# A change to a kernel

A Trainium2 kernel in raw Bass. Each change is traced through the code before it is run; then its result is given, and at the end why.

## The inputs

From the reference program:

~~~python
kernel_name = 'mk_perceiver_d2_seqx_r8_e801e3'
~~~

The reference program's inputs, by name, type and shape:

~~~text
x: float32 [1, 64, 128]
ctx_1024: float32 [1, 6272, 128]
L0_xattn_W: float32 [128, 128]
L0_xattn_b: float32 [128]
L0_attn_Wq: float32 [128, 128]
L0_attn_Wk: float32 [128, 128]
L0_attn_Wv: float32 [128, 128]
L0_attn_Wo: float32 [128, 128]
L0_attn_Wg1: float32 [128, 8]
L0_attn_Wg2: float32 [8, 128]
L0_attn_ln_w: float32 [128]
L0_attn_ln_b: float32 [128]
L0_ffn_attn_mask: bool [512, 512]
L0_ffn_Wg: float32 [128, 16]
L0_ffn_Wq: float32 [16, 128, 64]
L0_ffn_bq: float32 [16, 64]
L0_ffn_Wkv: float32 [16, 128, 128]
L0_ffn_bkv: float32 [16, 128]
L0_ffn_Wo: float32 [16, 64, 128]
L0_ffn_bo: float32 [128]
L0_ffn_ln_g: float32 [128]
L0_ffn_ln_b: float32 [128]
L1_xattn_qkv_w: float32 [384, 128]
L1_xattn_qkv_b: float32 [384]
L1_xattn_sa_out_w: float32 [128, 128]
L1_xattn_sa_out_b: float32 [128]
L1_xattn_in_proj_w: float32 [384, 128]
L1_xattn_in_proj_b: float32 [384]
L1_xattn_mha_out_w: float32 [128, 128]
L1_xattn_mha_out_b: float32 [128]
L1_xattn_lin1_w: float32 [512, 128]
L1_xattn_lin1_b: float32 [512]
L1_xattn_lin2_w: float32 [128, 512]
L1_xattn_lin2_b: float32 [128]
L1_xattn_ln1_g: float32 [128]
L1_xattn_ln1_b: float32 [128]
L1_xattn_ln2_g: float32 [128]
L1_xattn_ln2_b: float32 [128]
L1_xattn_ln3_g: float32 [128]
L1_xattn_ln3_b: float32 [128]
L1_attn_rms_w: float32 [128]
L1_attn_in_W: float32 [128, 512]
L1_attn_in_b: float32 [512]
L1_attn_conv_w: float32 [256, 4]
L1_attn_conv_b: float32 [256]
L1_attn_A_log: float32 [256, 16]
L1_attn_dbc_W: float32 [256, 48]
L1_attn_dbc_b: float32 [48]
L1_attn_dup_W: float32 [16, 256]
L1_attn_dup_b: float32 [256]
L1_attn_out_W: float32 [256, 128]
L1_attn_out_b: float32 [128]
L1_ffn_W_exp: float32 [128, 512]
L1_ffn_b_exp: float32 [512]
L1_ffn_up_weights: float32 [9, 256, 2, 2]
L1_ffn_up_bias: float32 [512]
L1_ffn_down_weights: float32 [9, 256, 2, 2]
L1_ffn_W_con: float32 [512, 128]
L1_ffn_b_con: float32 [128]
L1_ffn_down_bias: float32 [128]
~~~

## The kernel

This version passes the check below. Parts that the changes do not touch are left out, as marked.

~~~python
from contextlib import ExitStack
import numpy as np
import concourse.bass as bass
from concourse import mybir
T = 64
D = 128
M = 6272
TILES = M // D
CHUNK = 4
CHUNKS = -(-TILES // CHUNK)
HALF0 = 25
HALF1 = TILES - HALF0
H0, HD0 = 16, 8
H1, HD1 = 8, 16
PAIRS = H1 // 2
N = 16
DI = 256
FF = 512
FB = FF // D
STAGES = 9
LO = 5
RING = 4
EPS = 1e-5
RMS_EPS = 1e-6
FIRST = [("W0", D), ("ident", D), ("b0", 1), ("swap", D), ("pair_sum", D), ("stack", T), ("W0T", D)]
KV = [("WvT", D)]
MATS = [("Wq", D), ("Wk", D), ("Wv", D), ("Wg1", HD0), ("Wo", D), ("rotT", D), ("cosT", T), ("sinT", T),
# ... lines 28 to 30 left out
LATE = [("lin1T", FF), ("lin1_b", FB), ("lin2T", FB * D), ("rms_w", 1), ("in_W", 2 * DI), ("in_b", 4),
        ("conv_w", 8), ("conv_b", 2), ("A_log", 2 * N), ("dbc_W", 2 * 48), ("dup_b", 2), ("out_W", 2 * D),
        ("up_bias", FB)]
BFLY = [("exp", FF), ("conT", FF)]
PACKS = {"first": FIRST, "kv": KV, "mats": MATS, "late": LATE, "bfly": BFLY}
ROWS = ["b0", "sa_out_b", "mha_out_b", "lin2_b", "out_b", "b_con", "down_bias"]
WIDE = ["ffn_g", "ffn_b", "ln1_g", "ln1_b", "ln2_g", "ln2_b", "ln3_g", "ln3_b"]
SMALL = [("Wg2", D), ("dup_W", 2 * D), ("dt_b", 1), ("bc_b", 1), ("own", N), ("onesB", D), ("onesC", D),
         ("b_exp", 32), ("coef_lo", LO * 2 * 32), ("coef_hi", (STAGES - LO) * 2 * 16)]
def offsets(entries):
    at, out = 0, {}
    for name, width in entries:
        out[name] = (at, at + width)
        at += width
    return out, at
def build(nc, x_in, ctxT_in, ctxN_in, first_in, kv_in, mats_in, late_in, bfly_in, rows_in, wide_in, small_in, coef_in, out):
    f32 = mybir.dt.float32
    ACT = mybir.ActivationFunctionType
    ALU = mybir.AluOpType
    X = mybir.AxisListType.X
    ctx = ExitStack()
    with ctx:
        sems = {}
        def sem(name):
            if name not in sems:
                sems[name] = ctx.enter_context(nc.semaphore(name))
            return sems[name]
        def sb(name, *shape):
            return ctx.enter_context(nc.sbuf_tensor(name, list(shape), f32))
# ... lines 60 to 64 left out
        small = sb("p_small", 32, small_w)
        def of(p, name, lo=0, hi=None):
            a, b = place[p][name]
            return pack[p][:, a + lo:(a + hi if hi is not None else b)]
        def sm(name, rows):
            a, b = small_at[name]
            return small[0:rows, a:b]
        rows = sb("rows", 1, len(ROWS) * D)
        def row(name):
            i = ROWS.index(name)
            return rows[0:1, i * D:(i + 1) * D]
        wide = sb("wide", T, len(WIDE) * D)
        def wd(name):
            i = WIDE.index(name)
            return wide[:, i * D:(i + 1) * D]
        ident = of("first", "ident")
        ctxT = sb("ctxT", D, M)
        V = sb("V", D, TILES, D)
        scoresA = sb("scoresA", D, M)
        big = sb("big", D, M)
        ctxN = big[:, :].rearrange("p (t c) -> p t c", c=D)
        scores = [scoresA, big]
        pT = sb("pT", D, 4, CHUNK * D)
        coefs = sb("coefs", D, RING, 2, FF)
        x = sb("x", T, D)
        half_power = sb("half_power", T, 1)
        ones = sb("ones", 1, T)
        LN = 12
        stats, mv = sb("stats", T, 6 * LN), sb("mv", T, 2 * LN)
        var_eps, rstd = sb("var_eps", T, LN), sb("rstd", T, LN)
        norm = sb("norm", T, LN * D)
        def nm(i):
            return norm[:, i * D:(i + 1) * D]
        x1, x2, x3, x4, x5, x6 = (sb(f"x{i}", T, D) for i in range(1, 7))
        used = [0]
        def after(_name, parts, *shape):
            n = int(np.prod(shape))
            flat = V[0:parts].rearrange("p t c -> p (t c)")[:, used[0]:used[0] + n]
            used[0] += n
            assert used[0] <= M
            if len(shape) == 1:
                return flat
            names = "abc"[:len(shape)]
            return flat.rearrange(f"p ({' '.join(names)}) -> p {' '.join(names)}", **dict(zip(names, shape)))
# ... lines 109 to 119 left out
        gated, yT = sb("gated", T, D), sb("yT", D, T)
        x2b, zg, tgtT, vT, t1, z6T = sb("x2b", T, D), sb("zg", T, D), sb("tgtT", D, T), sb("vT", D, T), sb("t1", T, D), sb("z6T", D, T)
        xg, x_q, q_all = sb("xg", T, D), sb("x_q", T, D), sb("q_all", D, T)
        q_wide = sb("q_wide", D, H1, T)
        qk1 = sb("qk1", D, H1, T)
        cp1 = sb("cp1", D, PAIRS)
        max1, sum1 = sb("max1", D, PAIRS, 16), sb("sum1", D, PAIRS, 16)
        nmax1, l1, rl1 = sb("nmax1", D, PAIRS), sb("l1", D, PAIRS), sb("rl1", D, PAIRS)
        oS, ca, caT = sb("oS", D, 2, D), sb("ca", T, D), sb("caT", D, T)
        t2, z7T, x7g, x7, hT, t3, z8g, x3b = after("t2", T, D), after("z7T", D, T), after("x7g", T, D), after("x7", T, D), after("hT", D, FB, T), after("t3", T, D), after("z8g", T, D), sb("x3b", T, D)
        sq, msum, rms_h, hmT = after("sq", T, D), after("msum", T, 1), after("rms_h", T, D), after("hmT", D, T)
        pad = sb("pad", D, 2, T + 3)
        xc, tanh_xc, xs2 = after("xc", D, 2, T), after("tanh_xc", D, 2, T), after("xs2", D, 2, T)
        gT, tanh_g, gs2 = after("gT", D, 2, T), after("tanh_g", D, 2, T), after("gs2", D, 2, T)
# ... lines 134 to 143 left out
        partner = sb("partner", D, FF)
        wup, wdn = hidden["up"][STAGES % 2], after("wdn", D, FB, D)
        b_lo, b_hi = [sm("b_exp", 16), sb("b_lo", 16, 32)[:]], [sb("b_hiA", 32, 16)[:], sb("b_hiB", 32, 16)[:]]
        b_partner = sb("b_partner", 32, 32)
        beff = after("beff", D, FB)
        PS = ctx.enter_context(nc.psum_tensor("PS", [D, 8, 512], f32))
        S_BANKS, T_BANKS, O_BANKS, F_BANKS = (0, 1), (2, 3), (4, 7), (5, 6)
        def width(c):
            return min(CHUNK, TILES - CHUNK * c) * D
        STEPS = [("up", k) for k in range(STAGES)] + [("dn", k) for k in reversed(range(STAGES))]
        def by_scalar(g, c):
            return c % 2 == 1 and g < PAIRS - 1
        def ctxT_pieces(j):
            a = HALF0 * D
            return (1024 * j, min(1024 * j + 1024, a)), (a + 1024 * j, min(a + 1024 * j + 1024, M))
        def ctxN_pieces(j):
            return (8 * j, min(8 * j + 8, HALF0)), (HALF0 + 8 * j, min(HALF0 + 8 * j + 8, TILES))
        block = ctx.enter_context(nc.Block())
        @block.sync
        def _(sp):
            sp.dma_start(x[:], x_in).then_inc(sem("x_in"), 16)
            sp.dma_start(pack["first"][:], first_in).then_inc(sem("first_in"), 16)
            for j in range(4):
                for lo, hi in ctxT_pieces(j):
                    if lo < hi:
                        sp.dma_start(ctxT[:, lo:hi], ctxT_in[:, lo:hi]).then_inc(sem(f"ctxT_in{j}"), 16)
            for j in range(4):
                for lo, hi in ctxN_pieces(j):
                    if lo < hi:
                        sp.dma_start(ctxN[:, lo:hi, :], ctxN_in[:, lo:hi, :]).then_inc(sem(f"ctxN_in{j}"), 16)
                if j == 2:
                    sp.dma_start(rows[:], rows_in).then_inc(sem("rows_in"), 16)
                    sp.dma_start(pack["kv"][:], kv_in).then_inc(sem("kv_in"), 16)
            sp.dma_start(pack["mats"][:], mats_in).then_inc(sem("mats_in"), 16)
            sp.dma_start(small[:], small_in).then_inc(sem("small_in"), 16)
            sp.dma_start(pack["bfly"][:], bfly_in).then_inc(sem("bfly_in"), 16)
            sp.dma_start(wide[:], wide_in).then_inc(sem("wide_in"), 16)
            sp.dma_start(pack["late"][:], late_in).then_inc(sem("late_in"), 16)
            for i in range(2 * STAGES):
                if i >= RING:
                    sp.wait_ge(sem("coefs_used"), i - RING + 1)
                sp.dma_start(coefs[:, i % RING, :, :].rearrange("p j f -> p (j f)"), coef_in[i:i + 1, :].to_broadcast([D, 2 * FF])).then_inc(sem(f"coefs_in{i % RING}"), 16)
            sp.wait_ge(sem("x6"), 1)
            sp.dma_start(out, x6[:]).then_inc(sem("stored"), 16)
# ... lines 188 to 190 left out
            def rsqrt(i):
                pool.wait_ge(sem("var_ready"), i + 1)
                pool.tensor_tensor(rstd[:, i:i + 1], var_eps[:, i:i + 1], half_power[:], ALU.pow).then_inc(sem("rstd_ready"), 1)
            steps = [0]
            def link(ins):
                steps[0] += 1
                ins.then_inc(sem("pool_step"), 1)
                pool.wait_ge(sem("pool_step"), steps[0])
            def butterfly(dst, src, t, coef, stride):
                def half(ap, h):
                    return ap.rearrange("p (n h s) -> p n h s", h=2, s=stride)[:, :, h, :]
                for h in range(2):
                    link(pool.tensor_tensor(half(t, h), half(src, 1 - h), half(coef[:, 1, :], h), ALU.mult))
                link(pool.tensor_tensor(dst, src, coef[:, 0, :], ALU.mult))
                link(pool.tensor_tensor(dst, dst, t, ALU.add))
            stages = iter(enumerate(STEPS))
            def stage(n=1):
                for _ in range(n):
                    i, (which, k) = next(stages)
                    bufs, m = hidden[which], i % STAGES
                    pool.wait_ge(sem(f"coefs_in{i % RING}"), 16 * (i // RING + 1))
                    butterfly(bufs[(m + 1) % 2], bufs[m % 2], partner[:], coefs[:, i % RING], 1 << k)
                    pool.sem_inc(sem("coefs_used"), 1)
# ... lines 214 to 258 left out
        def _(act):
            A = act.activation
            fills = iter(range(CHUNKS))
            def fill(n=1):
                for _ in range(n):
                    c = next(fills)
                    act.wait_ge(sem("fill"), c + 1)
                    A(V[:, c * CHUNK:c * CHUNK + width(c) // D, :], PS[:, F_BANKS[c % 2], 0:width(c)].rearrange("p (t c) -> p t c", c=D),
                      ACT.Copy).then_inc(sem("fill_out"), 1)
            act.wait_ge(sem("nmax0"), 1)
            for j in range(7):
                P, w = (D, 512) if j < 6 else (T, D)
                s = scoresA[0:P, 512 * j:512 * j + w]
                A(s, s, ACT.Exp, bias=nmax0[0:P], accum_out=lsum[0:P, j:j + 1]).then_inc(sem("exp0"), 1)
            act.wait_ge(sem("nmaxM"), 1)
            A(w0[:], nmax0[:], ACT.Exp, scale=-1.0, bias=nmaxM[:]).then_inc(sem("w0"), 1)
            fill(1)
            act.wait_ge(sem("qkT"), 1)
            A(tanh_qk[:], PS[:, 0, 0:2 * T].rearrange("p (a n) -> p a n", a=2), ACT.Tanh, scale=0.5).then_inc(sem("tanh_qk"), 1)
            act.wait_ge(sem("g1"), 1)
            A(g1T[:], PS[0:HD0, 1, 0:T], ACT.Copy).then_inc(sem("g1T"), 1)
            act.wait_ge(sem("v0"), 1)
            act.wait_ge(sem("v_zero"), 1)
            for h in range(2):
                P = slice(T * h, T * h + T)
                A(v_halves[P, h, :], PS[P, 2, T * h:T * h + T], ACT.Copy).then_inc(sem("v_halves"), 1)
            act.wait_ge(sem("gate"), 1)
            A(tanh_gate[:], PS[0:T, 7, 256:256 + D], ACT.Tanh, scale=0.5).then_inc(sem("tanh_gate"), 1)
            fill(10)
            act.wait_ge(sem("v1"), 1)
            A(vT[:], PS[:, 1, 0:T], ACT.Identity, bias=of("mats", "sa_bv")).then_inc(sem("vT"), 1)
            fill(2)
            act.wait_ge(sem("late_in"), 16)
            A(expA[:].rearrange("p b n -> p (b n)"), of("late", "A_log"), ACT.Exp).then_inc(sem("expA"), 1)
            act.wait_ge(sem("b_turned"), 1)
            A(b_hi[0], PS[0:32, 7, 384:400], ACT.Copy).then_inc(sem("b_hi"), 1)
            def turned(g, c):
                n = g * CHUNKS + c
                act.wait_ge(sem("turned"), n + 1)
                if n >= 4:
                    act.wait_ge(sem("pv"), n - 3)
                A(pT[:, n % 4, 0:width(c)], PS[:, T_BANKS[n % 2], 0:width(c)], ACT.Copy).then_inc(sem("pT_act"), 1)
            for g in range(PAIRS):
                act.wait_ge(sem("nmax1"), g + 1)
                for c in range(CHUNKS + 2):
                    if c < CHUNKS:
                        s = scores[g % 2][:, 512 * c:512 * c + width(c)]
                        A(s, s, ACT.Exp, bias=nmax1[:, g:g + 1], accum_out=sum1[:, g, c:c + 1]).then_inc(sem("exp1"), 1)
                    if c >= 2 and by_scalar(g, c - 2):
                        turned(g, c - 2)
            act.wait_ge(sem("dn_turned"), 1)
            A(wdn[:, :, :], PS[:, 7, :].rearrange("p (b c) -> p b c", b=FB), ACT.Copy).then_inc(sem("wdn"), 1)
            act.wait_ge(sem("lin1_b"), 1)
            for b in (2, 3):
                A(hT[:, b, :], PS[:, 1, T * (b - 2):T * (b - 1)], ACT.Relu, bias=of("late", "lin1_b", b, b + 1)).then_inc(sem("h_act"), 1)
            act.wait_ge(sem("gate1"), 1)
            for b in range(2):
                A(gT[:, b, :], PS[:, 1, T * b:T * b + T], ACT.Identity, bias=of("late", "in_b", 2 + b, 3 + b)).then_inc(sem("gT"), 1)
            act.wait_ge(sem("gT"), 2)
            A(tanh_g[:], gT[:], ACT.Tanh, scale=0.5).then_inc(sem("tanh_g"), 1)
            act.wait_ge(sem("xc"), 1)
            A(tanh_xc[:], xc[:], ACT.Tanh, scale=0.5).then_inc(sem("tanh_xc"), 1)
            act.wait_ge(sem("dt_low"), 1)
            A(dtT[:], PS[0:N, 2, 0:T], ACT.Identity, scale=0.5, bias=sm("dt_b", N)).then_inc(sem("dtT"), 1)
            act.wait_ge(sem("zneg"), 1)
            A(ez[:], zneg[:], ACT.Exp).then_inc(sem("ez"), 1)
            act.wait_ge(sem("ez"), 1)
            A(lz[:], ez[:], ACT.Ln, bias=1.0).then_inc(sem("lz"), 1)
            for b in range(2):
                act.wait_ge(sem("dA"), b + 1)
                A(decay[:, b, :, 1:T], dA[:, b, :, 1:T], ACT.Exp, scale=-1.0).then_inc(sem("decay"), 1)
            act.wait_ge(sem("beff"), 1)
            act.wait_ge(sem("h6"), 1)
            for b in range(FB):
                A(gl6[:, b, :], PS[:, 0, T * b:T * b + T], ACT.Gelu, bias=beff[:, b:b + 1]).then_inc(sem("gelu"), 1)
        @block.vector
        def _(dve):
            steps = [0]
            def link(ins):
                steps[0] += 1
                ins.then_inc(sem("dve_step"), 1)
                dve.wait_ge(sem("dve_step"), steps[0])
            norms = [0]
            def layer_norm(src, eps=EPS):
                i = norms[0]
                norms[0] += 1
                link(dve.bn_stats(stats[:, 6 * i:6 * i + 6], src))
                link(dve.bn_aggr(mv[:, 2 * i:2 * i + 2], stats[:, 6 * i:6 * i + 6]))
                dve.tensor_scalar(var_eps[:, i:i + 1], mv[:, 2 * i + 1:2 * i + 2], eps, None, ALU.add).then_inc(sem("var_ready"), 1)
                dve.wait_ge(sem("rstd_ready"), i + 1)
                dve.tensor_scalar(nm(i), src, mv[:, 2 * i:2 * i + 1], rstd[:, i:i + 1], ALU.subtract, ALU.mult).then_inc(sem("normed"), 1)
            dve.memset(scoresA[T:D, 3072:3200], 0.0).then_inc(sem("scores_tail"), 1)
            dve.memset(cmax[T:D, 6:7], -3.0e38).then_inc(sem("cmax_tail"), 1)
            dve.memset(lsum[T:D, 6:7], 0.0).then_inc(sem("lsum_tail"), 1)
            dve.memset(v_halves[:], 0.0).then_inc(sem("v_zero"), 1)
            dve.memset(pad[:, :, 0:3], 0.0).then_inc(sem("pad_zero"), 1)
            dve.wait_ge(sem("x_in"), 16)
            layer_norm(x[:])
            dve.wait_ge(sem("norm_turned"), 1)
            dve.tensor_copy(xnT[:], PS[:, 7, 0:T].unsqueeze(1).to_broadcast([D, 2, T])).then_inc(sem("norm_columns"), 1)
            dve.wait_ge(sem("qW"), 1)
            dve.tensor_copy(qWT[:], PS[:, 7, 64:64 + T]).then_inc(sem("qWT"), 1)
            link(dve.tensor_copy(cp[:], PS[:, 7, 128:129]))
            for j in range(7):
                P, w = (D, 512) if j < 6 else (T, D)
                dve.wait_ge(sem("s0"), j + 1)
                dve.tensor_scalar(scoresA[0:P, 512 * j:512 * j + w], PS[0:P, S_BANKS[j % 2], 0:w], cp[0:P], None,
                                  ALU.add, ALU.max, accum_out=cmax[0:P, j:j + 1]).then_inc(sem("s0_out"), 1)
            dve.wait_ge(sem("s0_out"), 7)
            dve.wait_ge(sem("cmax_tail"), 1)
            dve.tensor_reduce(nmax0[:], cmax[:, 0:7], X, ALU.max, negate=True).then_inc(sem("nmax0"), 1)
            dve.wait_ge(sem("nmax_other"), 1)
            dve.tensor_tensor(nmaxM[:], PS[:, 7, 130:131], nmax0[:], ALU.min).then_inc(sem("nmaxM"), 1)
            for c in range(7):
                w = 512 if c < 6 else D
                dve.wait_ge(sem("turned0"), c + 1)
                if c >= 3:
                    dve.wait_ge(sem("pv0"), c - 2)
                dve.tensor_copy(pT[:, c % 3, 0:w], PS[:, T_BANKS[c % 2], 0:w]).then_inc(sem("pT0"), 1)
            dve.wait_ge(sem("exp0"), 7)
            dve.wait_ge(sem("lsum_tail"), 1)
# ... lines 380 to 385 left out
            dve.wait_ge(sem("pv0"), 7)
            dve.tensor_scalar(o_sc[:], PS[:, 4, 0:D], fac[:], None, ALU.mult).then_inc(sem("o_sc"), 1)
            dve.wait_ge(sem("att"), 1)
            dve.tensor_copy(attT[:], PS[:, 7, 192:192 + T]).then_inc(sem("attT"), 1)
# ... lines 390 to 397 left out
            link(dve.tensor_tensor(s2cos[:], s2[:], of("mats", "cosT").unsqueeze(1).to_broadcast([D, 2, T]), ALU.mult))
            dve.wait_ge(sem("rotated"), 1)
            link(dve.tensor_tensor(s2sin[:], PS[:, 3, 0:2 * T].rearrange("p (a n) -> p a n", a=2), of("mats", "sinT").unsqueeze(1).to_broadcast([D, 2, T]), ALU.mult))
# ... lines 401 to 403 left out
                                  of("mats", "head", 8 * h, 8 * h + 8).unsqueeze(2).to_broadcast([D, 8, T]), ALU.mult).then_inc(sem("q_heads"), 1)
            dve.wait_ge(sem("energy"), 1)
            dve.tensor_tensor(energy[:, :, :], PS[:, 0, :].rearrange("p (h n) -> p h n", h=8),
                              of("mats", "causal").unsqueeze(1).to_broadcast([D, 8, T]), ALU.mult).then_inc(sem("masked"), 1)
            dve.wait_ge(sem("tanh_gate"), 1)
            dve.wait_ge(sem("lin_att"), 1)
            link(dve.scalar_tensor_tensor(gated[:], tanh_gate[:], 1.0, PS[0:T, 1, 128:128 + D], ALU.add, ALU.mult))
            layer_norm(gated[:])
            dve.wait_ge(sem("norm_turned"), 3)
            dve.tensor_scalar(yT[:], PS[:, 4, 64:64 + T], of("mats", "ln_w"), of("mats", "ln_b"), ALU.mult, ALU.add).then_inc(sem("norm_columns"), 1)
            dve.wait_ge(sem("attn_out"), 1)
            dve.tensor_tensor(x2[:], PS[0:T, 4, 128:128 + D], x1[:], ALU.add).then_inc(sem("x2"), 1)
# ... lines 416 to 429 left out
            dve.wait_ge(sem("norm_turned"), 5)
            dve.tensor_scalar(z6T[:], PS[:, 0, 64:64 + T], of("mats", "ln1_g"), of("mats", "ln1_b"), ALU.mult, ALU.add).then_inc(sem("norm_columns"), 1)
            dve.wait_ge(sem("q1"), 1)
            for p in range(2):
                dve.tensor_scalar(q_wide[:, p, :], PS[:, 4, 256:256 + T], of("mats", "bq"), of("mats", "head1", p, p + 1), ALU.add, ALU.mult).then_inc(sem("q_wide"), 1)
            link(dve.tensor_scalar(q_all[:], PS[:, 4, 256:256 + T], of("mats", "bq"), None, ALU.add))
            dve.tensor_tensor(q_wide[:, 2:H1, :], q_all[:].unsqueeze(1).to_broadcast([D, H1 - 2, T]),
                              of("mats", "head1", 2, H1).unsqueeze(2).to_broadcast([D, H1 - 2, T]), ALU.mult).then_inc(sem("q_wide"), 1)
            for h in range(2):
                dve.wait_ge(sem("qk1"), h + 1)
                cols = slice(0, 2) if h == 0 else slice(2, H1)
                dve.tensor_copy(qk1[:, cols, :], PS[:, 2 + h, 0:(2 if h == 0 else 6) * T].rearrange("p (h n) -> p h n", n=T)).then_inc(sem("qk1_out"), 1)
                dve.tensor_copy(cp1[:, 0:1] if h == 0 else cp1[:, 1:PAIRS], PS[:, 2 + h, 480:481] if h == 0 else PS[:, 2 + h, 481:484]).then_inc(sem("cp1"), 1)
            dve.wait_ge(sem("cp1"), 2)
            def turned(g, c):
                n = g * CHUNKS + c
                dve.wait_ge(sem("turned"), n + 1)
                if n >= 4:
                    dve.wait_ge(sem("pv"), n - 3)
                dve.tensor_copy(pT[:, n % 4, 0:width(c)], PS[:, T_BANKS[n % 2], 0:width(c)]).then_inc(sem("pT_dve"), 1)
            def finish(g):
                dve.wait_ge(sem("exp1"), (g + 1) * CHUNKS)
                link(dve.reduce_sum(l1[:, g:g + 1], sum1[:, g, 0:CHUNKS], X))
                link(dve.reciprocal(rl1[:, g:g + 1], l1[:, g:g + 1]))
                dve.wait_ge(sem("pv"), (g + 1) * CHUNKS)
                if g >= 2:
                    dve.wait_ge(sem("heads"), g - 1)
                dve.tensor_copy(oS[:, g % 2, :], PS[:, O_BANKS[g % 2], 0:D]).then_inc(sem("oS"), 1)
                dve.wait_ge(sem("heads"), g + 1)
                for p in range(2):
                    P = slice(T * p, T * p + T)
                    dve.tensor_scalar(ca[:, 32 * g + HD1 * p:32 * g + HD1 * p + HD1], PS[P, 5, HD1 * p:HD1 * p + HD1],
                                      rl1[P, g:g + 1], None, ALU.mult).then_inc(sem("ca"), 1)
            for g in range(PAIRS + 1):
                for c in range(CHUNKS + 1):
                    if g < PAIRS and c < CHUNKS:
                        n = g * CHUNKS + c
                        dve.wait_ge(sem("s1"), n + 1)
                        if g >= 2 and c == 0:
                            dve.wait_ge(sem("turned"), (g - 1) * CHUNKS)
                        dve.tensor_scalar(scores[g % 2][:, 512 * c:512 * c + width(c)], PS[:, S_BANKS[n % 2], 0:width(c)], cp1[:, g:g + 1], None,
                                          ALU.add, ALU.max, accum_out=max1[:, g, c:c + 1]).then_inc(sem("s1_out"), 1)
                    if g >= 1 and c >= 1 and not by_scalar(g - 1, c - 1):
                        turned(g - 1, c - 1)
                if g < PAIRS:
                    dve.wait_ge(sem("s1_out"), (g + 1) * CHUNKS)
                    dve.tensor_reduce(nmax1[:, g:g + 1], max1[:, g, 0:CHUNKS], X, ALU.max, negate=True).then_inc(sem("nmax1"), 1)
                if g >= 1:
                    finish(g - 1)
            dve.wait_ge(sem("caT"), 1)
            dve.tensor_scalar(caT[:], PS[:, 0, 0:T], of("mats", "bv"), None, ALU.add).then_inc(sem("caT_out"), 1)
            dve.wait_ge(sem("mha"), 1)
            dve.wait_ge(sem("x_q"), 1)
            link(dve.tensor_tensor(t2[:], PS[0:T, 1, 256:256 + D], x_q[:], ALU.add))
            layer_norm(t2[:])
            dve.wait_ge(sem("late_in"), 16)
            dve.wait_ge(sem("b_columns"), 1)
            dve.tensor_tensor(beff[:], PS[:, 6, 0:FB], of("late", "up_bias"), ALU.add).then_inc(sem("beff"), 1)
            dve.wait_ge(sem("norm_turned"), 6)
            dve.tensor_scalar(z7T[:], PS[:, 2, 0:T], of("mats", "ln2_g"), of("mats", "ln2_b"), ALU.mult, ALU.add).then_inc(sem("norm_columns"), 1)
            dve.wait_ge(sem("lin1_a"), 1)
            for b in (0, 1):
                dve.tensor_scalar(hT[:, b, :], PS[:, 0, T * b:T * b + T], of("late", "lin1_b", b, b + 1), 0.0, ALU.add, ALU.max).then_inc(sem("h_dve"), 1)
            dve.wait_ge(sem("ff"), 1)
            dve.wait_ge(sem("x7"), 1)
# ... lines 495 to 505 left out
            dve.wait_ge(sem("rstd_ready"), 11)
            dve.tensor_scalar(rms_h[:], nm(9), rstd[:, 10:11], None, ALU.mult).then_inc(sem("rms_h"), 1)
            dve.wait_ge(sem("rmsT"), 1)
            dve.tensor_scalar(hmT[:], PS[:, 2, 256:256 + T], of("late", "rms_w"), None, ALU.mult).then_inc(sem("hmT"), 1)
            dve.wait_ge(sem("x_in1"), 1)
            dve.wait_ge(sem("pad_zero"), 1)
            for b in range(2):
                dve.tensor_scalar(pad[:, b, 3:3 + T], PS[:, 0, T * b:T * b + T], of("late", "in_b", b, b + 1), None, ALU.add).then_inc(sem("pad"), 1)
            dve.wait_ge(sem("pad"), 2)
            for k in range(4):
# ... lines 516 to 518 left out
                        ins = dve.tensor_scalar(xc[:, b, :], pad[:, b, 0:T], w, of("late", "conv_b", b, b + 1), ALU.mult, ALU.add)
# ... lines 520 to 535 left out
                dve.tensor_scalar(z[:, b, :], PS[:, 4, T * b:T * b + T], of("late", "dup_b", b, b + 1), None, ALU.add).then_inc(sem("z"), 1)
# ... lines 537 to 567 left out
        def _(pe):
            mm = pe.matmul
            def turn(out_, in_):
                return pe.transpose(out_, in_, ident[0:T, 0:T])
# ... lines 572 to 639 left out
            mm(PS[:, 0, T:2 * T], of("mats", "Wk"), xn1T[:, 0, :], start=True, stop=True).then_inc(sem("qkT"), 1)
            mm(PS[0:HD0, 1, 0:T], of("mats", "Wg1"), xn1T[:, 0, :], start=True, stop=True).then_inc(sem("g1"), 1)
            mm(PS[:, 2, 0:D], xn1T[:].rearrange("p a n -> p (a n)"), of("mats", "Wv"), start=True, stop=True).then_inc(sem("v0"), 1)
            pe.wait_ge(sem("s2"), 1)
            mm(PS[:, 3, 0:2 * T], of("mats", "rotT"), s2[:].rearrange("p a n -> p (a n)"), start=True, stop=True).then_inc(sem("rotated"), 1)
# ... lines 645 to 663 left out
            pe.wait_ge(sem("norm_columns"), 3)
            mm(PS[0:T, 4, 128:128 + D], yT[:], of("mats", "Wo"), start=True, stop=True).then_inc(sem("attn_out"), 1)
            fill(6)
            pe.wait_ge(sem("normed"), 6)
            turn(PS[:, 0, 0:T], nm(5)).then_inc(sem("norm_turned"), 1)
            pe.wait_ge(sem("norm_columns"), 4)
            mm(PS[:, 1, 0:T], of("mats", "saWvT"), tgtT[:], start=True, stop=True).then_inc(sem("v1"), 1)
            mm(PS[0:T, 2, 128:128 + D], ones[:], row("sa_out_b"), start=True, stop=False)
            pe.wait_ge(sem("vT"), 1)
            mm(PS[0:T, 2, 128:128 + D], vT[:], of("mats", "sa_outT"), start=False, stop=True).then_inc(sem("sa"), 1)
            fill(2)
            pe.wait_ge(sem("normed"), 7)
            turn(PS[:, 0, 64:64 + T], nm(6)).then_inc(sem("norm_turned"), 1)
            pe.wait_ge(sem("norm_columns"), 5)
            mm(PS[:, 4, 256:256 + T], of("mats", "WqT"), z6T[:], start=True, stop=True).then_inc(sem("q1"), 1)
            qw = q_wide[:].rearrange("p h n -> p (h n)")
            pe.wait_ge(sem("q_wide"), 2)
            mm(PS[:, 2, 0:2 * T], of("mats", "Wk1"), qw[:, 0:2 * T], start=True, stop=True)
            mm(PS[:, 2, 480:481], qw[:, 0:2 * T], of("mats", "bk"), start=True, stop=True).then_inc(sem("qk1"), 1)
            pe.wait_ge(sem("q_wide"), 3)
            mm(PS[:, 3, 0:6 * T], of("mats", "Wk1"), qw[:, 2 * T:], start=True, stop=True)
            for g in range(1, PAIRS):
                ins = mm(PS[:, 3, 480 + g:481 + g], qw[:, 2 * T * g:2 * T * g + 2 * T], of("mats", "bk"), start=True, stop=True)
            ins.then_inc(sem("qk1"), 1)
            pe.wait_ge(sem("qk1_out"), 1)
            def score(g, c):
                n = g * CHUNKS + c
                if n == CHUNKS:
                    pe.wait_ge(sem("qk1_out"), 2)
                if n >= 2:
                    pe.wait_ge(sem("s1_out"), n - 1)
                mm(PS[:, S_BANKS[n % 2], 0:width(c)], qk1[:, 2 * g:2 * g + 2, :].rearrange("p a n -> p (a n)"), ctxT[:, 512 * c:512 * c + width(c)],
                   start=True, stop=True).then_inc(sem("s1"), 1)
            def turn_weights(g, c):
                n = g * CHUNKS + c
                pe.wait_ge(sem("exp1"), n + 1)
                if n >= 2:
                    m = n - 2
                    even, odd = taken(m)
                    if not by_scalar(m // CHUNKS, m % CHUNKS):
                        pe.wait_ge(sem("pT_dve"), even)
                    else:
                        pe.wait_ge(sem("pT_act"), odd)
                for t in range(width(c) // D):
                    a = 512 * c + D * t
                    ins = pe.transpose(PS[:, T_BANKS[n % 2], D * t:D * t + D], scores[g % 2][:, a:a + D], ident)
                ins.then_inc(sem("turned"), 1)
            def taken(n):
                odd = sum(by_scalar(*divmod(i, CHUNKS)) for i in range(n + 1))
                return n + 1 - odd, odd
            def apply_weights(g, c):
                n = g * CHUNKS + c
                even, odd = taken(n)
                if not by_scalar(g, c):
                    pe.wait_ge(sem("pT_dve"), even)
                else:
                    pe.wait_ge(sem("pT_act"), odd)
                if g >= 2 and c == 0:
                    pe.wait_ge(sem("oS"), g - 1)
                for t in range(width(c) // D):
                    tile = CHUNK * c + t
                    ins = mm(PS[32 * t:32 * t + 32, O_BANKS[g % 2], 0:D], V[:, tile, 32 * g:32 * g + 32], pT[:, n % 4, D * t:D * t + D],
                             start=(c == 0), stop=(tile + CHUNK >= TILES))
                ins.then_inc(sem("pv"), 1)
            def heads(g):
                pe.wait_ge(sem("oS"), g + 1)
                if g:
                    pe.wait_ge(sem("ca"), 2 * g)
                mm(PS[:, 5, 0:32], oS[:, g % 2, :], of("mats", "sumsel"), start=True, stop=True).then_inc(sem("heads"), 1)
            pe.wait_ge(sem("b_lo"), 1)
            pe.transpose(PS[0:32, 7, 384:400], b_lo[LO % 2], ident[0:16, 0:16]).then_inc(sem("b_turned"), 1)
            pe.wait_ge(sem("fill_out"), CHUNKS)
            for g in range(PAIRS + 1):
                for c in range(CHUNKS + 2):
                    if g < PAIRS and c < CHUNKS:
                        score(g, c)
                    if g >= 1 and c < CHUNKS:
                        turn_weights(g - 1, c)
                    if g >= 1 and c >= 2:
                        apply_weights(g - 1, c - 2)
                if g >= 1:
                    heads(g - 1)
            pe.wait_ge(sem("ca"), 2 * PAIRS)
            turn(PS[:, 0, 0:T], ca[:]).then_inc(sem("caT"), 1)
            mm(PS[0:T, 1, 256:256 + D], ones[:], row("mha_out_b"), start=True, stop=False)
            pe.wait_ge(sem("caT_out"), 1)
            mm(PS[0:T, 1, 256:256 + D], caT[:], of("mats", "mha_outT"), start=False, stop=True).then_inc(sem("mha"), 1)
            pe.wait_ge(sem("b_up"), 1)
            b_up = b_hi[(STAGES - LO) % 2]
# ... lines 753 to 763 left out
            for b in (2, 3, 0, 1):
                ins = mm(PS[:, b // 2, T * (b % 2):T * (b % 2) + T], of("late", "lin1T", D * b, D * b + D), z7T[:], start=True, stop=True)
                if b % 2:
                    ins.then_inc(sem("lin1_b" if b == 3 else "lin1_a"), 1)
            mm(PS[0:T, 2, 128:128 + D], ones[:], row("lin2_b"), start=True, stop=False)
            pe.wait_ge(sem("h_act"), 2)
# ... lines 770 to 776 left out
            for b in range(4):
                ins = mm(PS[:, b // 2, T * (b % 2):T * (b % 2) + T], of("late", "in_W", D * b, D * b + D), hmT[:], start=True, stop=True)
                if b % 2:
                    ins.then_inc(sem("x_in1" if b == 1 else "gate1"), 1)
            pe.wait_ge(sem("xs2"), 1)
            dbc = of("late", "dbc_W").rearrange("p (b j) -> p b j", b=2)
# ... lines 783 to 818 left out
def shape_constants():
    eye = np.eye(D, dtype=np.float32)
    c = {"ident": eye, "swap": np.roll(eye, T, axis=0)}
    c["pair_sum"] = np.tile(np.eye(T, dtype=np.float32), (2, 2))
    c["stack"] = np.tile(np.eye(T, dtype=np.float32), (2, 1))
    inv = 1.0 / np.float32(10000.0) ** (np.arange(0, HD0, 2, dtype=np.float32) / np.float32(HD0))
    ang = np.arange(T, dtype=np.float32)[:, None] * inv[None, :].astype(np.float32)
    c["cosT"] = np.tile(np.cos(ang).T, (2 * H0, 1))
    c["sinT"] = np.tile(np.sin(ang).T, (2 * H0, 1))
# ... lines 828 to 835 left out
    c["sumsel"] = np.tile(np.eye(32, dtype=np.float32), (4, 1))
# ... lines 837 to 841 left out
def stage_weights(w, turned):
    f = np.arange(FF)
    out = np.empty((STAGES, 2, FF), w.dtype)
    for k in range(STAGES):
        s = 1 << k
        pair, second = (f // (2 * s)) * s + f % s, (f // s) % 2
        out[k, 0] = w[k, pair, second, second]
        i, j = (1 - second, second) if turned else (second, 1 - second)
        out[k, 1] = w[k, pair, i, j]
    return out
def kernel(**inputs):
# ... lines 853 to 856 left out
    def col(v):
        return v.reshape(-1, D).T
    def blocks(w):
        return w.reshape(-1, D, w.shape[1]).transpose(1, 0, 2).reshape(D, -1)
# ... lines 861 to 903 left out
    aps = {k: nc.dram_tensor(k, v.shape, mybir.dt.from_np(v.dtype), kind="ExternalInput").ap() for k, v in arrays.items()}
    out = nc.dram_tensor("out", (T, D), mybir.dt.float32, kind="ExternalOutput").ap()
# ... lines 906 to 909 left out
~~~

## The check

Each version is built for the chip and then run in the instruction-level simulator with its race detector on. The run must end, and the outputs must be finite and agree with the reference within bounds. A version can fail by a data race, a semaphore race, a deadlock, NaN or inf, wrong values, a read of memory that it has not written, or a refusal by the build. The simulator fills memory that was never written with NaN and refuses most reads of bytes that still belong to an earlier tile.

## Change 1, to the kernel above

~~~diff
--- before.py
+++ after.py
@@ -13,6 +13,9 @@
 H0, HD0 = 16, 8
 H1, HD1 = 8, 16
 PAIRS = H1 // 2
+HV = HD1 + 1
+STEPS1 = PAIRS * CHUNKS
+LAG = CHUNKS + 2
 N = 16
 DI = 256
 FF = 512
@@ -79,12 +82,13 @@
             return wide[:, i * D:(i + 1) * D]
         ident = of("first", "ident")
         ctxT = sb("ctxT", D, M)
-        V = sb("V", D, TILES, D)
+        V = sb("V", D, TILES * H1 * HV + 16)
+        v_parts = V[:, 0:TILES * H1 * HV].rearrange("p (t h d) -> p t h d", h=H1, d=HV)
         scoresA = sb("scoresA", D, M)
         big = sb("big", D, M)
         ctxN = big[:, :].rearrange("p (t c) -> p t c", c=D)
         scores = [scoresA, big]
-        pT = sb("pT", D, 4, CHUNK * D)
+        pT = sb("pT", D, 3, CHUNK * D)
         coefs = sb("coefs", D, RING, 2, FF)
         x = sb("x", T, D)
         half_power = sb("half_power", T, 1)
@@ -99,7 +103,7 @@
         used = [0]
         def after(_name, parts, *shape):
             n = int(np.prod(shape))
-            flat = V[0:parts].rearrange("p t c -> p (t c)")[:, used[0]:used[0] + n]
+            flat = V[0:parts, used[0]:used[0] + n]
             used[0] += n
             assert used[0] <= M
             if len(shape) == 1:
@@ -123,8 +127,10 @@
         q_wide = sb("q_wide", D, H1, T)
         qk1 = sb("qk1", D, H1, T)
         cp1 = sb("cp1", D, PAIRS)
-        max1, sum1 = sb("max1", D, PAIRS, 16), sb("sum1", D, PAIRS, 16)
-        nmax1, l1, rl1 = sb("nmax1", D, PAIRS), sb("l1", D, PAIRS), sb("rl1", D, PAIRS)
+        run_max = sb("run_max", D, 2, CHUNK, D)
+        tile_max = sb("tile_max", D, D)
+        max1, minus1, rl1 = (sb(n, D, PAIRS) for n in ("max1", "minus1", "rl1"))
+        shift_cols, shift = sb("shift_cols", D, D), sb("shift", D, 2, D)
         oS, ca, caT = sb("oS", D, 2, D), sb("ca", T, D), sb("caT", D, T)
         t2, z7T, x7g, x7, hT, t3, z8g, x3b = after("t2", T, D), after("z7T", D, T), after("x7g", T, D), after("x7", T, D), after("hT", D, FB, T), after("t3", T, D), after("z8g", T, D), sb("x3b", T, D)
         sq, msum, rms_h, hmT = after("sq", T, D), after("msum", T, 1), after("rms_h", T, D), after("hmT", D, T)
@@ -147,12 +153,13 @@
         b_partner = sb("b_partner", 32, 32)
         beff = after("beff", D, FB)
         PS = ctx.enter_context(nc.psum_tensor("PS", [D, 8, 512], f32))
-        S_BANKS, T_BANKS, O_BANKS, F_BANKS = (0, 1), (2, 3), (4, 7), (5, 6)
+        S_BANKS, T_BANKS, O_BANKS, F_BANKS = (0, 1, 6, 2), (2, 3), (4, 7), (5, 6)
         def width(c):
             return min(CHUNK, TILES - CHUNK * c) * D
         STEPS = [("up", k) for k in range(STAGES)] + [("dn", k) for k in reversed(range(STAGES))]
-        def by_scalar(g, c):
-            return c % 2 == 1 and g < PAIRS - 1
+        def chunk1(n):
+            g, c = divmod(n, CHUNKS)
+            return scores[g % 2][:, 512 * c:512 * c + width(c)]
         def ctxT_pieces(j):
             a = HALF0 * D
             return (1024 * j, min(1024 * j + 1024, a)), (a + 1024 * j, min(a + 1024 * j + 1024, M))
@@ -263,7 +270,7 @@
                 for _ in range(n):
                     c = next(fills)
                     act.wait_ge(sem("fill"), c + 1)
-                    A(V[:, c * CHUNK:c * CHUNK + width(c) // D, :], PS[:, F_BANKS[c % 2], 0:width(c)].rearrange("p (t c) -> p t c", c=D),
+                    A(v_parts[:, c * CHUNK:c * CHUNK + width(c) // D, :, 0:HD1], PS[:, F_BANKS[c % 2], 0:width(c)].rearrange("p (t h d) -> p t h d", h=H1, d=HD1),
                       ACT.Copy).then_inc(sem("fill_out"), 1)
             act.wait_ge(sem("nmax0"), 1)
             for j in range(7):
@@ -292,20 +299,15 @@
             A(expA[:].rearrange("p b n -> p (b n)"), of("late", "A_log"), ACT.Exp).then_inc(sem("expA"), 1)
             act.wait_ge(sem("b_turned"), 1)
             A(b_hi[0], PS[0:32, 7, 384:400], ACT.Copy).then_inc(sem("b_hi"), 1)
-            def turned(g, c):
-                n = g * CHUNKS + c
-                act.wait_ge(sem("turned"), n + 1)
-                if n >= 4:
-                    act.wait_ge(sem("pv"), n - 3)
-                A(pT[:, n % 4, 0:width(c)], PS[:, T_BANKS[n % 2], 0:width(c)], ACT.Copy).then_inc(sem("pT_act"), 1)
-            for g in range(PAIRS):
-                act.wait_ge(sem("nmax1"), g + 1)
-                for c in range(CHUNKS + 2):
-                    if c < CHUNKS:
-                        s = scores[g % 2][:, 512 * c:512 * c + width(c)]
-                        A(s, s, ACT.Exp, bias=nmax1[:, g:g + 1], accum_out=sum1[:, g, c:c + 1]).then_inc(sem("exp1"), 1)
-                    if c >= 2 and by_scalar(g, c - 2):
-                        turned(g, c - 2)
+            for n in range(STEPS1 + LAG):
+                if n < STEPS1:
+                    act.wait_ge(sem("s1"), n + 1)
+                    if n >= 2 * CHUNKS:
+                        act.wait_ge(sem("pv"), n - 2 * CHUNKS + 1)
+                    A(chunk1(n), PS[:, S_BANKS[n % 4], 0:width(n % CHUNKS)], ACT.Copy).then_inc(sem("s1_out"), 1)
+                if n >= LAG:
+                    act.wait_ge(sem("shifted"), n - LAG + 1)
+                    A(chunk1(n - LAG), chunk1(n - LAG), ACT.Exp).then_inc(sem("exp1"), 1)
             act.wait_ge(sem("dn_turned"), 1)
             A(wdn[:, :, :], PS[:, 7, :].rearrange("p (b c) -> p b c", b=FB), ACT.Copy).then_inc(sem("wdn"), 1)
             act.wait_ge(sem("lin1_b"), 1)
@@ -347,6 +349,8 @@
                 dve.tensor_scalar(var_eps[:, i:i + 1], mv[:, 2 * i + 1:2 * i + 2], eps, None, ALU.add).then_inc(sem("var_ready"), 1)
                 dve.wait_ge(sem("rstd_ready"), i + 1)
                 dve.tensor_scalar(nm(i), src, mv[:, 2 * i:2 * i + 1], rstd[:, i:i + 1], ALU.subtract, ALU.mult).then_inc(sem("normed"), 1)
+            dve.memset(v_parts[:, :, :, HD1:HV], 1.0).then_inc(sem("v_ones"), 1)
+            dve.memset(V[:, TILES * H1 * HV:], 0.0).then_inc(sem("v_ones"), 1)
             dve.memset(scoresA[T:D, 3072:3200], 0.0).then_inc(sem("scores_tail"), 1)
             dve.memset(cmax[T:D, 6:7], -3.0e38).then_inc(sem("cmax_tail"), 1)
             dve.memset(lsum[T:D, 6:7], 0.0).then_inc(sem("lsum_tail"), 1)
@@ -441,41 +445,47 @@
                 dve.tensor_copy(qk1[:, cols, :], PS[:, 2 + h, 0:(2 if h == 0 else 6) * T].rearrange("p (h n) -> p h n", n=T)).then_inc(sem("qk1_out"), 1)
                 dve.tensor_copy(cp1[:, 0:1] if h == 0 else cp1[:, 1:PAIRS], PS[:, 2 + h, 480:481] if h == 0 else PS[:, 2 + h, 481:484]).then_inc(sem("cp1"), 1)
             dve.wait_ge(sem("cp1"), 2)
-            def turned(g, c):
-                n = g * CHUNKS + c
-                dve.wait_ge(sem("turned"), n + 1)
-                if n >= 4:
-                    dve.wait_ge(sem("pv"), n - 3)
-                dve.tensor_copy(pT[:, n % 4, 0:width(c)], PS[:, T_BANKS[n % 2], 0:width(c)]).then_inc(sem("pT_dve"), 1)
-            def finish(g):
-                dve.wait_ge(sem("exp1"), (g + 1) * CHUNKS)
-                link(dve.reduce_sum(l1[:, g:g + 1], sum1[:, g, 0:CHUNKS], X))
-                link(dve.reciprocal(rl1[:, g:g + 1], l1[:, g:g + 1]))
-                dve.wait_ge(sem("pv"), (g + 1) * CHUNKS)
-                if g >= 2:
-                    dve.wait_ge(sem("heads"), g - 1)
-                dve.tensor_copy(oS[:, g % 2, :], PS[:, O_BANKS[g % 2], 0:D]).then_inc(sem("oS"), 1)
-                dve.wait_ge(sem("heads"), g + 1)
-                for p in range(2):
-                    P = slice(T * p, T * p + T)
-                    dve.tensor_scalar(ca[:, 32 * g + HD1 * p:32 * g + HD1 * p + HD1], PS[P, 5, HD1 * p:HD1 * p + HD1],
-                                      rl1[P, g:g + 1], None, ALU.mult).then_inc(sem("ca"), 1)
-            for g in range(PAIRS + 1):
-                for c in range(CHUNKS + 1):
-                    if g < PAIRS and c < CHUNKS:
-                        n = g * CHUNKS + c
-                        dve.wait_ge(sem("s1"), n + 1)
-                        if g >= 2 and c == 0:
-                            dve.wait_ge(sem("turned"), (g - 1) * CHUNKS)
-                        dve.tensor_scalar(scores[g % 2][:, 512 * c:512 * c + width(c)], PS[:, S_BANKS[n % 2], 0:width(c)], cp1[:, g:g + 1], None,
-                                          ALU.add, ALU.max, accum_out=max1[:, g, c:c + 1]).then_inc(sem("s1_out"), 1)
-                    if g >= 1 and c >= 1 and not by_scalar(g - 1, c - 1):
-                        turned(g - 1, c - 1)
-                if g < PAIRS:
-                    dve.wait_ge(sem("s1_out"), (g + 1) * CHUNKS)
-                    dve.tensor_reduce(nmax1[:, g:g + 1], max1[:, g, 0:CHUNKS], X, ALU.max, negate=True).then_inc(sem("nmax1"), 1)
-                if g >= 1:
-                    finish(g - 1)
+            def by_tile(ap):
+                return ap.rearrange("p (t q) -> p t q", q=D)
+            for n in range(STEPS1 + LAG + 4):
+                g, c = divmod(n, CHUNKS)
+                if n < STEPS1:
+                    dve.wait_ge(sem("s1_out"), n + 1)
+                    if c:
+                        dve.wait_ge(sem("run_max"), n)
+                    w = width(c) // D
+                    m = run_max[:, g % 2, 0:w, :]
+                    if c == 0:
+                        dve.tensor_copy(m, by_tile(chunk1(n))).then_inc(sem("run_max"), 1)
+                    else:
+                        dve.tensor_tensor(m, m, by_tile(chunk1(n)), ALU.max).then_inc(sem("run_max"), 1)
+                    if c == CHUNKS - 1:
+                        dve.wait_ge(sem("run_max"), n + 1)
+                        dve.tensor_reduce(tile_max[:], run_max[:, g % 2].rearrange("p t q -> p q t"), X, ALU.max).then_inc(sem("tile_max"), 1)
+                if n >= LAG and n < STEPS1 + LAG:
+                    m = n - LAG
+                    dve.wait_ge(sem("shift"), m // CHUNKS + 1)
+                    t = by_tile(chunk1(m))
+                    dve.tensor_tensor(t, t, shift[:, m // CHUNKS % 2:m // CHUNKS % 2 + 1, :].to_broadcast([D, width(m % CHUNKS) // D, D]), ALU.add).then_inc(sem("shifted"), 1)
+                if c == 0 and 1 <= g <= PAIRS:
+                    dve.wait_ge(sem("max_turned"), g)
+                    link(dve.tensor_reduce(max1[:, g - 1:g], PS[:, 3, 0:D], X, ALU.max))
+                    link(dve.tensor_scalar(minus1[:, g - 1:g], max1[:, g - 1:g], cp1[:, g - 1:g], -1.0, ALU.add, ALU.mult))
+                    dve.tensor_scalar(shift_cols[:], minus1[:, g - 1:g].to_broadcast([D, D]), cp1[:, g - 1:g], None, ALU.add).then_inc(sem("shift_cols"), 1)
+                if c == 1 and 1 <= g <= PAIRS:
+                    dve.wait_ge(sem("shift_rows"), g)
+                    dve.tensor_copy(shift[:, (g - 1) % 2, :], PS[:, 3, D:2 * D]).then_inc(sem("shift"), 1)
+                done, late = divmod(n - LAG - CHUNKS, CHUNKS)
+                if 0 <= done < PAIRS and late == 1:
+                    dve.wait_ge(sem("pv"), (done + 1) * CHUNKS)
+                    dve.tensor_copy(oS[:, done % 2, :], PS[:, O_BANKS[done % 2], 0:D]).then_inc(sem("oS"), 1)
+                if 0 <= done < PAIRS and late == 3:
+                    dve.wait_ge(sem("heads"), done + 1)
+                    link(dve.reciprocal(rl1[:, done:done + 1], PS[:, 5, HD1:HV]))
+                    for p in range(2):
+                        P = slice(T * p, T * p + T)
+                        a = 2 * HD1 * done + HD1 * p
+                        dve.tensor_scalar(ca[:, a:a + HD1], PS[P, 5, 0:HD1], rl1[P, done:done + 1], None, ALU.mult).then_inc(sem("ca"), 1)
             dve.wait_ge(sem("caT"), 1)
             dve.tensor_scalar(caT[:], PS[:, 0, 0:T], of("mats", "bv"), None, ALU.add).then_inc(sem("caT_out"), 1)
             dve.wait_ge(sem("mha"), 1)
@@ -686,63 +696,54 @@
                 ins = mm(PS[:, 3, 480 + g:481 + g], qw[:, 2 * T * g:2 * T * g + 2 * T], of("mats", "bk"), start=True, stop=True)
             ins.then_inc(sem("qk1"), 1)
             pe.wait_ge(sem("qk1_out"), 1)
-            def score(g, c):
-                n = g * CHUNKS + c
+            def score(n):
+                g, c = divmod(n, CHUNKS)
+                if n == 3:
+                    pe.wait_ge(sem("cp1"), 1)
                 if n == CHUNKS:
                     pe.wait_ge(sem("qk1_out"), 2)
-                if n >= 2:
-                    pe.wait_ge(sem("s1_out"), n - 1)
-                mm(PS[:, S_BANKS[n % 2], 0:width(c)], qk1[:, 2 * g:2 * g + 2, :].rearrange("p a n -> p (a n)"), ctxT[:, 512 * c:512 * c + width(c)],
-                   start=True, stop=True).then_inc(sem("s1"), 1)
-            def turn_weights(g, c):
-                n = g * CHUNKS + c
-                pe.wait_ge(sem("exp1"), n + 1)
-                if n >= 2:
-                    m = n - 2
-                    even, odd = taken(m)
-                    if not by_scalar(m // CHUNKS, m % CHUNKS):
-                        pe.wait_ge(sem("pT_dve"), even)
-                    else:
-                        pe.wait_ge(sem("pT_act"), odd)
+                if n >= 4:
+                    pe.wait_ge(sem("s1_out"), n - 3)
                 for t in range(width(c) // D):
                     a = 512 * c + D * t
-                    ins = pe.transpose(PS[:, T_BANKS[n % 2], D * t:D * t + D], scores[g % 2][:, a:a + D], ident)
-                ins.then_inc(sem("turned"), 1)
-            def taken(n):
-                odd = sum(by_scalar(*divmod(i, CHUNKS)) for i in range(n + 1))
-                return n + 1 - odd, odd
-            def apply_weights(g, c):
-                n = g * CHUNKS + c
-                even, odd = taken(n)
-                if not by_scalar(g, c):
-                    pe.wait_ge(sem("pT_dve"), even)
-                else:
-                    pe.wait_ge(sem("pT_act"), odd)
+                    ins = mm(PS[:, S_BANKS[n % 4], D * t:D * t + D], ctxT[:, a:a + D], qk1[:, 2 * g:2 * g + 2, :].rearrange("p a n -> p (a n)"), start=True, stop=True)
+                ins.then_inc(sem("s1"), 1)
+            def apply_weights(n):
+                g, c = divmod(n, CHUNKS)
+                pe.wait_ge(sem("exp1"), n + 1)
                 if g >= 2 and c == 0:
                     pe.wait_ge(sem("oS"), g - 1)
-                for t in range(width(c) // D):
-                    tile = CHUNK * c + t
-                    ins = mm(PS[32 * t:32 * t + 32, O_BANKS[g % 2], 0:D], V[:, tile, 32 * g:32 * g + 32], pT[:, n % 4, D * t:D * t + D],
-                             start=(c == 0), stop=(tile + CHUNK >= TILES))
+                for p in range(2):
+                    for t in range(width(c) // D):
+                        tile = CHUNK * c + t
+                        a = (tile * H1 + 2 * g + p) * HV
+                        ins = mm(PS[32 * t:32 * t + 32, O_BANKS[g % 2], T * p:T * p + T], V[:, a:a + 32], chunk1(n)[:, D * t + T * p:D * t + T * p + T],
+                                 start=(c == 0 and p == 0), stop=(p == 1 and tile + CHUNK >= TILES))
                 ins.then_inc(sem("pv"), 1)
-            def heads(g):
-                pe.wait_ge(sem("oS"), g + 1)
-                if g:
-                    pe.wait_ge(sem("ca"), 2 * g)
-                mm(PS[:, 5, 0:32], oS[:, g % 2, :], of("mats", "sumsel"), start=True, stop=True).then_inc(sem("heads"), 1)
             pe.wait_ge(sem("b_lo"), 1)
             pe.transpose(PS[0:32, 7, 384:400], b_lo[LO % 2], ident[0:16, 0:16]).then_inc(sem("b_turned"), 1)
             pe.wait_ge(sem("fill_out"), CHUNKS)
-            for g in range(PAIRS + 1):
-                for c in range(CHUNKS + 2):
-                    if g < PAIRS and c < CHUNKS:
-                        score(g, c)
-                    if g >= 1 and c < CHUNKS:
-                        turn_weights(g - 1, c)
-                    if g >= 1 and c >= 2:
-                        apply_weights(g - 1, c - 2)
-                if g >= 1:
-                    heads(g - 1)
+            pe.wait_ge(sem("v_ones"), 2)
+            for n in range(STEPS1 + LAG + 4):
+                g, c = divmod(n, CHUNKS)
+                if n < STEPS1:
+                    score(n)
+                if LAG < n <= STEPS1 + LAG:
+                    apply_weights(n - LAG - 1)
+                if c == 0 and 1 <= g <= PAIRS:
+                    pe.wait_ge(sem("tile_max"), g)
+                    if g >= 2:
+                        pe.wait_ge(sem("shift"), g - 1)
+                    pe.transpose(PS[:, 3, 0:D], tile_max[:], ident).then_inc(sem("max_turned"), 1)
+                if c == 1 and 1 <= g <= PAIRS:
+                    pe.wait_ge(sem("shift_cols"), g)
+                    mm(PS[:, 3, D:2 * D], shift_cols[:], ident, start=True, stop=True).then_inc(sem("shift_rows"), 1)
+                done, late = divmod(n - LAG - CHUNKS, CHUNKS)
+                if 0 <= done < PAIRS and late == 2:
+                    pe.wait_ge(sem("oS"), done + 1)
+                    if done:
+                        pe.wait_ge(sem("ca"), 2 * done)
+                    mm(PS[:, 5, 0:32], oS[:, done % 2, :], of("mats", "sumsel"), start=True, stop=True).then_inc(sem("heads"), 1)
             pe.wait_ge(sem("ca"), 2 * PAIRS)
             turn(PS[:, 0, 0:T], ca[:]).then_inc(sem("caT"), 1)
             mm(PS[0:T, 1, 256:256 + D], ones[:], row("mha_out_b"), start=True, stop=False)
~~~

### Trace

1. Hunks in order.
- Constants: HV = 17, STEPS1 = 4·13 = 52, LAG = 15.
- V becomes flat, 49·136 + 16 = 6680 columns, with view `v_parts`. pT goes from 4 slots to 3.
- `after` slices flat V.
- max1/sum1/nmax1/l1 are replaced by run_max, tile_max, max1, minus1, shift_cols, shift.
- S_BANKS is (0, 1, 6, 2); `by_scalar` gives way to `chunk1`.
- ACT fill writes 16 of every 17 columns. The ACT loop copies scores out of PSUM and later exponentiates in place.
- DVE gains two memsets on `v_ones` and a new main loop.
- PE gets new score, apply_weights and main loop; the weight transposes go.

2. V indices. `a = (tile * H1 + 2 * g + p) * HV`: first 0:32; tile 20, g=1, p=1 gives 163·17 = 2771:2803; last (48·8+7)·17 = 6647:6679, inside 6680. Each read covers 16 values, the one, and 15 columns of the next head. Who writes them? Fills write 0:16 of each head, `v_parts[:, :, :, HD1:HV]` the ones, `V[:, TILES * H1 * HV:]` the 16 tail zeros. PE has `wait_ge(sem("fill_out"), CHUNKS)` and `wait_ge(sem("v_ones"), 2)`, which is the total of the two memsets. Every byte is written and finite. ACT and DVE writes are interleaved but disjoint. `after` stays within 6272 columns, and its printed users follow the last pv.

3. Orientation. Score now has lhsT = ctxT tile and rhs = qk1, so PSUM holds [key, query], 128 columns per tile. The maximum over tiles, the transpose and the reduce give max1 per query. minus1 = -(max1 + cp1); shift_cols = minus1 + cp1 = -max1, up to rounding. `mm(PS[:, 3, D:2 * D], shift_cols[:], ident` gives -max1[query] on every key partition. A per-query constant cancels in the softmax, so dropping cp1 from the exponent is sound. Exponents are about 0 or less, so no overflow follows.

4. Does the one-tile chunk 12 break the maximum? w=1 there, and only run_max slot 0 is updated; slots 1–3 were written at c=0 with w=4. The reduce of all four slots reads written data, after `wait_ge(sem("run_max"), n + 1)`.

5. Accumulation bits. At c=0, p=0, t=0..3 start in quadrants 0..3, each clearing its quadrant of the bank. Then p=1 comes with start False onto columns 64:128. Would it add to stale data? The Trainium skill's PSUM page says a first matmul clears the whole 2 KiB bank on its quadrants, and a later one overwrites where the bit is clear. Because p is the outer loop, all four clears precede p=1, and p=1, coming with start False, never clears p=0. Later chunks accumulate in both halves. The stop appears only on p=1; that page says the last flag behaves like none. The sums hold.

6. Result rows. oS row 32t+j: j<16 values, j=16 the exponential sum, the rest unused finite numbers. sumsel adds the four quadrants, so PS[q,5,0:16] is the numerator and column 16 the denominator. `reciprocal(rl1..., PS[:, 5, HD1:HV])` takes column 16 and is linked before ca reads it. Column offset 2·16·done + 16p equals the old 32g + 16p.

7. Score banks. n=0,1,2,3 use 0,1,6,2. Bank 6 was a fill bank, freed by fill_out 13. Bank 2 was being read for qk1 and cp1: `if n == 3: wait cp1 1` covers both, since qk1_out 1 was also waited. n=4 waits s1_out 1, n=30 waits 27, n=51 waits 48: each is exactly the ACT copy of n-4. Bank 3 is first rewritten at n=13 after tile_max 1, which DVE reaches only beyond its `wait_ge(sem("cp1"), 2)`. So no bank has two engines at once here.

8. Bank 3 within a pair. The transpose waits tile_max g and, for g>=2, shift g-1. The broadcast product waits shift_cols g, which follows the linked read of 0:D. DVE copies 128:256 after shift_rows g. Columns and reads alternate under semaphores.

9. Score buffers. The ACT copy at n=26 overwrites chunk 0 after `wait_ge(sem("pv"), n - 2 * CHUNKS + 1)` = 1; n=51 waits pv 26, chunk 25. apply waits exp1, exp waits shifted, so DVE is finished with the chunk too. The first writes to scoresA and big come after s1, which PE issues behind its phase-0 reads; matmuls complete in program order.

10. Does DVE read its own unfinished results? run_max n is waited for c>0. At c=0 of g=2, the earlier reduce from that buffer was acknowledged through max_turned. max1 and minus1 are linked. The shift copy at n=14 is awaited by shift 1 at n=15. shift buffer 0 is rewritten at n=40; its last reader, n=27, lies behind pv 13 taken at n=29. tile_max and shift_cols are rewritten only after max_turned and shift_rows.

11. Deadlock, by trips. n=13: PE issues score 13 first, then waits tile_max 1; DVE finished that at n=12 from s1_out 13. DVE n=13 needs s1_out 14, available. n=14: PE score 14, then shift_cols 1 from DVE n=13. n=15: DVE adds shift, ACT copies 15 and then exponentiates chunk 0. n=16: PE applies chunk 0. ACT n=26 needs pv 1, issued at n=16. n=28: apply 12 needs exp1 13 from ACT n=27. n=29: DVE takes pv 13; PE n=30 takes oS 1; DVE n=31 takes heads 1.

12. Later trips. PE n=42 (apply 26, bank 4) needs oS 1, old; n=55 needs oS 2, made at DVE n=42 from pv 26. Tail: apply 51 at n=67; done=3 gives oS at 68, heads at 69, ca at 70, and the range ends at 70. ACT ends at n=66 with exp 51. Each wait points to an earlier trip or to work issued first in the same trip.

13. Output buffers. heads waits ca 2·done before rewriting bank 5. oS slot 0 is rewritten at n=55 behind heads 1, taken at n=31. Bank 4's rewrite waits oS. Bank 7's 384:400 is read by ACT before its exp1 14 which gates the g=1 apply. After the loop, ca 8 implies all ACT copies and pv are over, so banks 0, 1, 2, 6 are free.

14. Operands. PSUM is touched only by PE, ACT and DVE; each DVE instruction has at most one PSUM input; all are fp32. The shift broadcast [D,1,D] to [D,w,D] matches t. Removed names have no printed reader left; pT's remaining use is `c % 3`, which fits three slots.

15. Space. Growth is V +1632, pT -2048, run_max +4096, max1/sum1 -512, tile_max and shift_cols +1024, shift +1024: 5216 bytes per partition. The total cannot be formed, as several allocations are in lines left out (lines 28–30, 60–64, 109–119, 134–143). Semaphores rise by a handful of names.

16. Weighing. The riskiest new access is the p=1 matmul without start, closed by the p-outer loop with `start=(c == 0 and p == 0)`; next is the reuse of bank 2, closed by the cp1 wait at n=3. No fault follows from the printed lines; space is the remaining uncertainty. The forecast is a pass.

Verdict before the run: it passes the check (chance of passing: 79 in 100).

### Result

The version passed the check.

## Why change 1 passed

A near version failed with a data race:

~~~text
PsumBankConflict: PSUM bank conflict (core 0): PE WRITE(PS) and the earlier DVE READ(PS) both use PSUM bank 2, partitions 0-31, and nothing orders them: the earlier instruction is DVE instruction #83 and engine PE is only synchronized with DVE instructions through #82.
Prior Instruction I-895 : DVE TensorCopy out=[dt.float32@cp1_set:[[4, 128], [1, 1]]] in=[dt.float32@PS_set+1504:[[4096, 128], [1, 1]]]  update:S[cp1]++1
[cut]
~~~

From that version to this one:

~~~diff
--- before.py
+++ after.py
@@ -699,4 +699,6 @@
             def score(n):
                 g, c = divmod(n, CHUNKS)
+                if n == 3:
+                    pe.wait_ge(sem("cp1"), 1)
                 if n == CHUNKS:
                     pe.wait_ge(sem("qk1_out"), 2)
@@ -717,5 +719,5 @@
                         a = (tile * H1 + 2 * g + p) * HV
                         ins = mm(PS[32 * t:32 * t + 32, O_BANKS[g % 2], T * p:T * p + T], V[:, a:a + 32], chunk1(n)[:, D * t + T * p:D * t + T * p + T],
-                                 start=(c == 0), stop=(tile + CHUNK >= TILES))
+                                 start=(c == 0 and p == 0), stop=(p == 1 and tile + CHUNK >= TILES))
                 ins.then_inc(sem("pv"), 1)
             pe.wait_ge(sem("b_lo"), 1)
~~~

The easiest place to break was PSUM bank 2. With `S_BANKS` = `(0, 1, 6, 2)`, `score(3)` writes the bank that DVE still reads for `qk1` and then `cp1`.

PE waits `qk1_out` 1 before the scores, and for n < 4 no `s1_out` wait applies. DVE issues the `cp1` copy after the `qk1` copy that increments `qk1_out`, so that wait does not cover the `cp1` read. The line `pe.wait_ge(sem("cp1"), 1)` at n == 3 does.

The near version lacks it. Its message names the DVE TensorCopy into `cp1` from PS+1504, which is bank 2, column 480, as instruction #83, with PE synchronized only through #82. #82 is likely the `qk1` copy. The message does not print the PE instruction; it is likely the first matmul of `score(3)`.

In the kernel before the change, scores used banks 0 and 1. Bank 2 was next written by the weight transposes, behind `exp1`, `nmax1` and DVE's `cp1` wait of 2.

The other differing line is `start=(c == 0 and p == 0)`. By the Trainium skill's PSUM page a start clears the bits of the whole bank on its quadrants. With `start=(c == 0)`, the p = 1 start would clear p = 0's bits, and chunk 1 would overwrite chunk 0's sums. That failure was not run, as the race stopped first.

On a chip. No chip run of this version is shown, and a pass in the simulator leaves that open.

The trace in hindsight. The forecast was right. Step 7 decided the bank 2 question: it paired n = 3 with bank 2 and closed it with `if n == 3: wait cp1 1`, the line whose absence fails in the near version. Step 5 closed the accumulation bits by the same rule that the second differing line needs. Step 16 put that first and bank 2 second; the one failing run shows only bank 2. The pass settles the space doubt of step 15, whose growth recounts to 5216 bytes, and the deadlock trips of steps 11 and 12 for this run. Step 15 rested on left-out allocations, and steps 2 and 14 speak only of printed users.

To carry over. When a bank rotation is widened onto a bank that held another result, list every read of that bank and check that the semaphore waited on follows the last of them, not the first. When one matmul group is split into column halves of a bank that accumulate together, check which matmul alone in each quadrant may carry the start flag.
